# A change to a kernel

A Trainium2 kernel in raw Bass. Each change is traced through the code before it is run; then its result is given, and at the end why.

## The inputs

From the reference program:

~~~python
kernel_name = 'mk_perceiver_d2_seqx_r4_4dc64f'
~~~

The reference program's inputs, by name, type and shape:

~~~text
x: float32 [16, 64, 256]
ctx_1024: float32 [16, 1601, 256]
L0_xattn_Wq: float32 [256, 256]
L0_xattn_bq: float32 [256]
L0_xattn_Wk: float32 [256, 256]
L0_xattn_bk: float32 [256]
L0_xattn_Wv: float32 [256, 256]
L0_xattn_bv: float32 [256]
L0_attn_in_proj_w: float32 [1024, 256]
L0_attn_in_proj_b: float32 [1024]
L0_attn_conv_w: float32 [512, 1, 4]
L0_attn_conv_b: float32 [512]
L0_attn_x_proj_w: float32 [48, 512]
L0_attn_dt_proj_w: float32 [512, 16]
L0_attn_dt_proj_b: float32 [512]
L0_attn_A_log: float32 [512, 16]
L0_attn_D_param: float32 [512]
L0_attn_out_proj_w: float32 [256, 512]
L0_attn_out_proj_b: float32 [256]
L0_ffn_W_fc: float32 [1024, 256]
L0_ffn_W_proj: float32 [256, 1024]
L1_xattn_Wq: float32 [256, 256]
L1_xattn_bq: float32 [256]
L1_xattn_Wk: float32 [256, 256]
L1_xattn_bk: float32 [256]
L1_xattn_Wv: float32 [256, 256]
L1_xattn_bv: float32 [256]
L1_xattn_Wo: float32 [256, 256]
L1_xattn_bo: float32 [256]
L1_attn_Wq: float32 [256, 256]
L1_attn_bq: float32 [256]
L1_attn_Wk: float32 [256, 256]
L1_attn_bk: float32 [256]
L1_attn_Wv: float32 [256, 256]
L1_attn_bv: float32 [256]
L1_attn_Wo: float32 [256, 256]
L1_attn_bo: float32 [256]
L1_attn_Wtq: float32 [2, 256]
L1_attn_btq: float32 [2]
L1_attn_Wfq: float32 [256, 2]
L1_attn_bfq: float32 [256]
L1_ffn_gate_w: float32 [256, 8]
L1_ffn_gate_b: float32 [8]
L1_ffn_w1: float32 [8, 256, 256]
L1_ffn_b1: float32 [8, 256]
L1_ffn_w2: float32 [8, 256, 256]
L1_ffn_b2: float32 [8, 256]
~~~

## The kernel

This version passes the check below. Parts that the changes do not touch are left out, as marked.

~~~python
from contextlib import ExitStack
import numpy as np
import concourse.bass as bass
from concourse import mybir
F32 = mybir.dt.float32
F32R = mybir.dt.float32r
BF16 = mybir.dt.bfloat16
U32 = mybir.dt.uint32
ALU = mybir.AluOpType
ACT = mybir.ActivationFunctionType
AX = mybir.AxisListType
P = 128
B, L, D = 16, 64, 256
LK = 1601
TOK = B * L
TILES = TOK // P
KD = D // P
HALF = 512
# ... lines 19 to 28 left out
H, DH = 16, 16
# ... lines 30 to 44 left out
    def sb(name, shape, dt=F32):
        return ctx.enter_context(nc.sbuf_tensor(name, shape, dt))
    def ps(name, shape=(P, HALF), dt=F32):
        return ctx.enter_context(nc.psum_tensor(name, list(shape), dt))
    def sem(name):
        return ctx.enter_context(nc.semaphore(name))
# ... lines 51 to 54 left out
def rowvec(k, name):
    return k.rows[:, ROWV[name], :]
# ... lines 57 to 65 left out
def load_rest(e, k, i, r):
    for rows in (slice(0, 64), slice(64, REST)):
        e.dma_start(k.cR[r][rows, :, :], k.ctx[2 * i:2 * i + 2, MAIN + rows.start:MAIN + rows.stop, :].rearrange("b p d -> p b d")
# ... lines 69 to 83 left out
def cross_attention(nc, k, first_loads, columns, constants, loads):
    scale = 1.0 / float(D) ** 0.5
    with ExitStack() as ctx:
        sb, ps, sem = tools(nc, ctx)
# ... lines 88 to 93 left out
        qkT = sb("qkT", [P, KD, TOK])
# ... lines 95 to 103 left out
        on = sb("on", [P, D])
        onT = sb("onT", [P, KD, P])
        S = ps("S", [P, 4 * HALF])
# ... lines 107 to 352 left out
        def _(e):
            def keep_turned():
                e.wait_ge(s_fold, 1)
                e.activation(wqT[:, :, 0:D], O[:, :].rearrange("p (c n) -> p c n", c=KD), ACT.Copy).then_inc(s_fs, 1)
            def keep_bias():
                e.wait_ge(s_fold, 2)
                e.activation(qcol, tps[1][:, 0:KD], ACT.Copy).then_inc(s_fs, 1)
            def keep_fold():
                e.wait_ge(s_fold, 3)
                e.activation(wqk[:, :, :], tps[0][:, :].rearrange("p (c n) -> p c n", c=KD), ACT.Copy).then_inc(s_fs, 1)
# ... lines 363 to 377 left out
            def move_normed(n):
                e.wait_ge(s_tn, n + 1)
                src = (bank[0], bank[1], tps[0][:, :], tps[1][:, :])[n]
                e.activation(k.xT[:, :, 2 * n * P:(2 * n + 2) * P].rearrange("p c (u n) -> p c u n", u=2),
                             src.rearrange("p (u c n) -> p c u n", u=2, c=KD), ACT.Copy).then_inc(s_xT, 1)
# ... lines 383 to 386 left out
            def move_first(g, src):
                a, u = GROUPS[g][0] * P, len(GROUPS[g])
                e.wait_ge(s_t0, g + 1)
                e.activation(k.xT[:, :, a:a + u * P].rearrange("p c (u n) -> p c u n", u=u),
                             src.rearrange("p (u c n) -> p c u n", u=u, c=KD), ACT.Copy).then_inc(s_e0, 1)
# ... lines 392 to 412 left out
            for i in range(1, TILES + 2):
                if i >= 2:
# ... lines 415 to 417 left out
                    e.activation(onT[:, :, :], X[:, 0:D].rearrange("p (c n) -> p c n", c=KD), ACT.Copy
# ... lines 419 to 437 left out
        def _(e):
# ... lines 439 to 486 left out
            def evacuate(i, g):
# ... lines 488 to 491 left out
                rows = n_keys(c0)
                e.tensor_copy(pT[0:rows, c0:c0 + n, :],
                              tps[g % 2][0:rows, 0:n * P].rearrange("p (c n) -> p c n", n=P)).then_inc(s_te, 1)
# ... lines 495 to 578 left out
def load_states(e, m, g):
    h = UNITS[2 * g // DS][0]
    n = 2 * g % DS
    rows = m.b_dram[h, n:n + 2, :].rearrange("n t -> (n t)")
    e.dma_start(m.bs[g % SLOTS][:, :, :].rearrange("p n t -> p (n t)"),
                rows.unsqueeze(0).to_broadcast([P, 2 * HALF])).then_inc(m.s_bs[g % SLOTS], 16)
def mamba(nc, k, m, loads):
    with ExitStack() as ctx:
        sb, ps, sem = tools(nc, ctx)
# ... lines 588 to 592 left out
        S = [k.xn[:, 4:8, :].rearrange("p t d -> p (t d)")] + [k.w_in[:, i, :] for i in range(2)]
# ... lines 594 to 596 left out
        T = ps("T", [P, 2 * HALF])
# ... lines 598 to 664 left out
        def _(e):
            loads(e)
            for h in range(2):
# ... lines 668 to 671 left out
                e.dma_start(m.b_dram[h], m.rows[B_AT:B_AT + DS, h * HALF:(h + 1) * HALF]).then_inc(s_bd, 16)
# ... lines 673 to 721 left out
        def _(e):
# ... lines 723 to 746 left out
            def keep_rows(h):
                e.wait_ge(s_fp, pe_at["xj", h])
                e.activation(m.rows[:, h * HALF:(h + 1) * HALF], xq[h], ACT.Copy).then_inc(s_fa, 1)
# ... lines 750 to 819 left out
            def weigh(s, b):
# ... lines 821 to 823 left out
                for q in (2 * b, 2 * b + 1):
                    if q < 3 or not on_dve(s):
                        i = e.activation(weighed[s % 2][:, q * Q:(q + 1) * Q], T[:, q * Q:(q + 1) * Q], ACT.Copy,
# ... lines 827 to 829 left out
            e.activation(qT, Y[:, 0:HALF], ACT.Copy).then_inc(s_wt, 1)
            e.wait_ge(s_fp, pe_at["wT", 1])
            e.activation(kTb[:, :, 0:D], Y[:, HALF:2 * HALF].rearrange("p (c n) -> p c n", c=KD), ACT.Copy).then_inc(s_wt, 1)
            e.wait_ge(s_fp, pe_at["vo", 0])
            e.activation(vT, T[:, HALF:2 * HALF], ACT.Copy).then_inc(s_vo, 1)
# ... lines 835 to 838 left out
            e.activation(k.w5[0][:, :, :], qk[:, :, 0:D], ACT.Copy)
            e.activation(k.w5v[:, :, D + 2], qk[:, :, D], ACT.Copy)
            e.activation(k.bq5[:, :], Y[:, qk_at:qk_at + KD], ACT.Copy)
            e.activation(k.btq[:, 2:3], Y[:, qk_at + KD:qk_at + KD + 1], ACT.Copy).then_inc(s_qt, 1)
            e.wait_ge(s_fp, pe_at["vo", 1])
            e.activation(k.wfq[0:1, :], spare[0:1, 0:D], ACT.Copy)
            e.activation(k.w5v[:, :, 0:D], T[:, HALF:2 * HALF].rearrange("p (c n) -> p c n", c=KD), ACT.Copy).then_inc(s_vo, 1)
# ... lines 846 to 864 left out
        def _(e):
# ... lines 866 to 880 left out
            def keep_rows():
                e.wait_ge(s_fp, pe_at["xj", 1])
                e.tensor_copy(m.rows[:, HALF:2 * HALF], xq[1]).then_inc(s_xe, 1)
# ... lines 884 to 980 left out
        def _(e):
# ... lines 982 to 1038 left out
            def dt_proj(h):
# ... lines 1040 to 1045 left out
                for c in range(CH):
                    at = slice(2 * DS * c, 2 * DS * c + DTR)
                    i = e.matmul(dq[c], k.w_dt[at, :], m.rows[at, h * HALF:(h + 1) * HALF], start=True, stop=True)
# ... lines 1049 to 1063 left out
            e.wait_ge(k.s_w5, k.n_w5)
# ... lines 1065 to 1072 left out
            for t in range(TILES):
                i = e.transpose(T[:, t * 2 * DS:(t + 1) * 2 * DS], m.rows[32:64, t * P:(t + 1) * P], k.ident[32:64, 32:64])
# ... lines 1075 to 1135 left out
SPAN = 32
HC = H * SPAN // P
LEAD = 3
def ffn_and_heads(nc, k):
    beta, thr, spikes = 0.9, 1.0, 5
    scale = float(DH) ** -0.5
    with ExitStack() as ctx:
        sb, ps, sem = tools(nc, ctx)
# ... lines 1144 to 1173 left out
        on = sb("hon", [P, D])
# ... lines 1175 to 1179 left out
        S = k.banks
        T = [ps(f"hT{i}") for i in range(2)]
# ... lines 1182 to 1229 left out
        pe_steps = [("out", 2), ("t2", 0), ("t2", 1), *fc(0), ("t2", 2), ("out", 3), ("cb", 0), ("pr", 0), ("kp", 0),
                    ("cb", 1), *fc(1), ("t2", 3), ("vp", 0), ("pr", 1), *fc(2), ("t3", 0), ("kp", 1), ("pr", 2), *fc(3), ("t3", 1),
                    ("pr", 3), ("vp", 1), ("t3", 2), ("kp", 2), ("vp", 2), ("kp", 3), ("vp", 3), ("t3", 3),
                    ("qp",), ("row",), ("qk", 0), ("sum",), ("reT",), ("sumsq",), ("qk", 1), ("pf", 0), ("pf", 1)]
        ac_steps = [("r2", 1), ("x2", 0), ("x2", 1), ("r2", 2), *sq(0), ("x2", 2), ("cv", 0), ("r2", 3), ("y", 0),
                    *sq(1), ("r3", 0), ("x2", 3), ("v", 0), ("y", 1), *sq(2), ("x3", 0), ("r3", 1), ("y", 2), *sq(3), ("x3", 1),
                    ("r3", 2), ("y", 3), ("v", 1), ("x3", 2), ("v", 2), ("v", 3), ("r3", 3), ("x3", 3),
                    ("nrm",), ("qk", 0), ("reT",), ("qk", 1), ("std",)]
# ... lines 1238 to 1259 left out
        def _(e):
# ... lines 1261 to 1371 left out
            def scores(t, part):
# ... lines 1373 to 1380 left out
                for c in range(HC):
                    for j in (part, part + 2):
                        rows, h = slice(j * SPAN, j * SPAN + DH), j * HC + c
                        for b in range(2):
                            i = e.matmul(S[t % 2][64 * b:64 * b + 64, h * L:(h + 1) * L], qT[t % 4][rows, c, 64 * b:64 * b + 64],
                                         kT[t % 4][rows, c, 64 * b:64 * b + 64], start=part == 0 and c == 0, stop=False,
# ... lines 1387 to 1475 left out
            def phases(g):
                e.wait_ge(k.s_w5, k.n_w5)
# ... lines 1478 to 1492 left out
            def turn_phases():
# ... lines 1494 to 1497 left out
                done(j, "reT")
            def project_turned(g):
                ac("reT")
                for u in range(2):
                    t = 2 * g + u
                    j = e.matmul((ROW, QK[0])[g][:, u * D:(u + 1) * D], k.reT[:, t * P:(t + 1) * P], k.wfq[:, :],
# ... lines 1504 to 1576 left out
        def _(e):
# ... lines 1578 to 1584 left out
            def move_turned2(q):
                pe("t2", q)
                done(e.activation(k.xT[:, :, 2 * q * P:(2 * q + 2) * P].rearrange("p c (u n) -> p c u n", u=2),
                                  normed[q][:, :].rearrange("p (u c n) -> p c u n", u=2, c=KD), ACT.Copy), "x2", q)
# ... lines 1589 to 1599 left out
            def move_y(q):
# ... lines 1601 to 1603 left out
                done(e.activation(y[q % 2][:, :], yp[q % 2], ACT.Copy), "y", q)
            def move_values(p):
# ... lines 1606 to 1608 left out
                done(e.activation(k.vx[:, 2 * p:2 * p + 2, :, 0:DH], T[0][:, :].rearrange("p (u h d) -> p u h d", u=2, d=DH),
                                  ACT.Copy), "v", p)
# ... lines 1611 to 1614 left out
            def move_normed3(q):
                pe("t3", q)
                done(e.activation(k.xT[:, :, 2 * q * P:(2 * q + 2) * P].rearrange("p c (u n) -> p c u n", u=2),
                                  T[0][:, :].rearrange("p (u c n) -> p c u n", u=2, c=KD), ACT.Copy), "x3", q)
            def move_turned(t, g):
# ... lines 1620 to 1622 left out
                e.activation(pT[:, 4 * g:4 * g + 4, :], T[0][:, :].rearrange("p (u n) -> p u n", n=P), ACT.Copy
                             ).then_inc(s_te, 1)
            def move_out(t):
# ... lines 1626 to 1628 left out
                e.activation(onT[:, :, :], T[1][:, 0:D].rearrange("p (c n) -> p c n", c=KD), ACT.Copy).then_inc(s_oe, 1)
            def move_rotated(t, part):
# ... lines 1631 to 1634 left out
                e.activation(dst[:, :, :], T[1][:, :].rearrange("p (c n) -> p c n", n=P), ACT.Copy
# ... lines 1636 to 1643 left out
            def move_normed(n):
                e.wait_ge(s_tx, n + 1)
                e.activation(k.xT[:, :, 2 * n * P:(2 * n + 2) * P].rearrange("p c (u n) -> p c u n", u=2),
                             (O if n == 3 else T[1])[:, :].rearrange("p (u c n) -> p c u n", u=2, c=KD), ACT.Copy
# ... lines 1648 to 1652 left out
                    root(0)
                if tile(i - 2):
                    move_out(i - 2)
                if tile(i - 1):
                    move_turned(i - 1, 1)
                if tile(i + 2):
                    move_rotated(i + 2, 0)
                if i == 2:
                    root3(3)
                if tile(i):
                    exponentials(i)
                if tile(i + 2):
                    move_rotated(i + 2, 1)
                if i in (1, 5):
                    e.activation(warm[:, :], k.ident[:, 0:1], ACT.Sqrt)
                if i in (6, 7):
                    move_normed(i - 6)
            def move_phase(m):
                pe("qk", m)
                done(e.activation(k.w_in[:, m, 0:HALF], QK[m], ACT.Identity, bias=k.bq5[:, m:m + 1]), "qk", m)
            root2(1)
            move_turned2(0)
            move_turned2(1)
            root2(2)
            squares(0)
            move_turned2(2)
            pe("cb", 0)
            done(e.activation(bvT[:, :, :], X[:, 0:D].rearrange("p (c n) -> p c n", c=KD), ACT.Copy), "cv", 0)
            root2(3)
            move_y(0)
            squares(1)
            root3(0)
            move_turned2(3)
            move_values(0)
            move_y(1)
            squares(2)
            move_normed3(0)
            root3(1)
            move_y(2)
            squares(3)
            move_rotated(0, 0)
            move_normed3(1)
            root3(2)
            move_y(3)
            move_rotated(0, 1)
            move_rotated(1, 0)
            move_values(1)
            move_rotated(1, 1)
            move_normed3(2)
            step(0)
            move_values(2)
            move_values(3)
            step(1)
            step(2)
            move_normed3(3)
            for i in range(3, TILES + 1):
                step(i)
            ve("nrm2")
            done(e.activation(k.nrm[:, 1, first], k.nrm[:, 0, first], ACT.Sqrt), "nrm")
# ... lines 1712 to 1718 stand in the diff
            done(e.activation(std, var, ACT.Sqrt), "std")
            move_normed(2)
# ... lines 1721 to 1726 stand in the diff
            for r in range(2):
                e.memset(rot[r][:, :, DH:SPAN], 0.0).then_inc(s_z, 1)
            e.wait_ge(s_fp, pe_at["out", 3])
            for r in range(2):
                e.memset(v2[r][:, :, :, :, :], 0.0).then_inc(s_z, 1)
            hd = DH // 2
            sn = [k.trig[:, 1, i * hd:(i + 1) * hd].unsqueeze(1).to_broadcast([P, 2 * H, hd]) for i in range(2)]
            e.wait_ge(k.s_w4, k.n_w4)
            cs = k.trig[:, 0, :].unsqueeze(1).to_broadcast([P, 2 * H, DH])
            def turn_pairs(t):
                e.wait_ge(s_b, t + 1)
                e.wait_ge(s_fv, ve_at["k", t // 2])
                if t >= LEAD:
                    e.wait_ge(s_v2, t - LEAD + 1)
                if t >= 2:
                    e.wait_ge(s_rt, t - 1)
                e.tensor_tensor(t1[t % 2][:, :, :], k.qkb[:, t, :, :], cs, ALU.mult)
                e.tensor_tensor(t2[t % 2][:, :, 0:hd], k.qkb[:, t, :, hd:DH], sn[0], ALU.mult)
                e.tensor_tensor(t2[t % 2][:, :, hd:DH], k.qkb[:, t, :, 0:hd], sn[1], ALU.mult).then_inc(s_sn, 1)
            def spread_values(t):
                e.wait_ge(s_sn, min(t + LEAD, TILES))
                e.wait_ge(k.s_vs[t // 2 % 2], 32 * (t // 4 + 1))
                if t >= 2:
                    e.wait_ge(s_pv, t - 1)
                for u in range(2):
                    rows = slice(64 * u, 64 * u + 64)
                    for b in range(2):
                        src = (k.vx if b == u else k.vs)[rows, t, :, :].rearrange("p (h w) d -> p h w d", w=2)
                        j = e.tensor_copy(v2[t % 2][rows, :, b, u, :], src[:, :, u, :])
                j.then_inc(s_v2, 1)
            for t in range(LEAD):
                turn_pairs(t)
            for t in range(TILES):
                spread_values(t)
                if tile(t + LEAD):
                    turn_pairs(t + LEAD)
        @block.vector
        def _(e):
            bias = rowvec(k, "bq4").rearrange("p (h d) -> p h d", d=DH)
            e.wait_ge(k.s_w4, k.n_w4)
            pe = lambda *name: e.wait_ge(s_fp, pe_at[name])
            ac = lambda *name: e.wait_ge(s_fa, ac_at[name])
            own = lambda *name: e.wait_ge(s_fv, ve_at[name])
            def done(ins, *name):
                mark(ins, ve_at, "ve", s_fv, *name)
            def residual2(g):
                if g > 1:
                    pe("out", g)
                x = k.x[:, 2 * g:2 * g + 2, :].rearrange("p t d -> p (t d)")
                done(e.tensor_tensor(x, x, fp[1] if g == 1 else normed[g][:, :], ALU.add), "rs", g)
                own("rs", g)
                for t in (2 * g, 2 * g + 1):
                    j = tile_stats(e, k, t)
                done(j, "st2", g)
            def deviations2(q):
                ts = slice(2 * q, 2 * q + 2)
                own("st2", q)
                for t in (2 * q, 2 * q + 1):
                    j = e.bn_aggr(mv2[:, t, :], k.stats[:, t, :])
# ... lines 1786 to 2053 left out
def phase_and_experts(nc, k, out):
    scale = 1.0 / float(D) ** 0.5
    n_pairs = float(L * L)
    with ExitStack() as ctx:
        sb, ps, sem = tools(nc, ctx)
# ... lines 2059 to 2077 left out
        reT = k.reT
# ... lines 2079 to 2089 left out
        BK = [ps(f"BK{i}") for i in range(8)]
        HB, OB = BK[0:2], BK[2:4]
# ... lines 2092 to 2094 left out
        RE = 4
# ... lines 2096 to 2130 left out
        pe_steps = [("scores", 0), ("v", 0, 0), ("pT", 0), ("v", 0, 1), ("pv", 0, 0), ("pv", 0, 1), ("qk", 0), ("qp",),
                    ("qk", 1), ("row",), ("v", 1, 0), ("sum",), ("v", 1, 1), ("sumsq",), ("scores", 1), ("reT",),
                    ("pT", 1), ("pf", 0), ("pf", 1), ("pv", 1, 0), ("pv", 1, 1)]
        ac_steps = [("exp0", 0), ("exp", 0), ("v", 0, 0), ("pT", 0), ("v", 0, 1), ("qk", 0), ("qk", 1), ("nrm",),
                    ("v", 1, 0), ("v", 1, 1), ("std",), ("reT",), ("exp0", 1), ("exp", 1), ("pT", 1)]
# ... lines 2136 to 2167 left out
        def _(e):
# ... lines 2169 to 2171 left out
            def phases(g):
                ve("masked", 0)
                for t in (HT + 2 * g, HT + 2 * g + 1):
                    for c in range(KD):
                        i = e.matmul(BK[SUMS][:, 3 * t:3 * t + 3], k.xT[:, c, t * P:(t + 1) * P], k.w5v[:, c, D:D + 3],
# ... lines 2177 to 2179 left out
            def project(m):
                for c in range(KD):
                    i = e.matmul(BK[QK[m]][:, :], k.w5[0][:, c, m * P:(m + 1) * P], k.xT[:, c, HALF:TOK], start=c == 0, stop=c == 1)
                done(i, "qk", m)
            def spread_rows():
                ve("diag")
                done(e.matmul(BK[ROW][:, :], k.same_batch[:, :], diag.rearrange("p g t n -> p (g t n)"), start=True, stop=True),
                     "row")
            def batch_sum():
                ve("rowsum")
                done(e.matmul(BK[SUMS][:, 64:64 + HT], k.same_batch[:, :], rowsum[:, half(1)], start=True, stop=True), "sum")
            def batch_squares():
                ve("rowsq")
                done(e.matmul(BK[SUMS][:, 128:128 + HT], k.same_batch[:, :], rowsq[:, half(1)], start=True, stop=True), "sumsq")
            def scores(h):
                if h:
                    ac("v", 1, 1)
                for u, t in enumerate(tiles_of(h)):
                    for c in range(KD):
                        for b in range(2):
                            q = slice(t * P + 64 * b, t * P + 64 * b + 64)
                            i = e.matmul(BK[SC[h]][64 * b:64 * b + 64, u * L:(u + 1) * L], qT[:, c, q],
# ... lines 2202 to 2204 left out
            def turn_phases():
                ve("re")
                ac("v", 1, 0)
                for u, t in enumerate(tiles_of(1)):
                    i = e.transpose(BK[RE][0:5, u * P:(u + 1) * P], re[:, t, :], k.ident[:, :])
                done(i, "reT")
            def values(h, g, parts=(0, 1)):
                if h:
                    ac("qk", g)
                for u in parts:
                    t = HT * h + 2 * g + u
                    for c in range(KD):
                        i = e.matmul(BK[VB[h][g]][:, u * D:(u + 1) * D], k.xT[:, c, t * P:(t + 1) * P], k.w5v[:, c, 0:D],
# ... lines 2218 to 2220 left out
            def project_phase(g):
                ac("reT")
                if g:
                    ve("var")
                for u in range(2):
                    t = HT + 2 * g + u
                    i = e.matmul(BK[PF[g]][:, u * D:(u + 1) * D], reT[:, t * P:(t + 1) * P], k.wfq[:, :], start=True, stop=True)
                done(i, "pf", g)
            def turn(h):
# ... lines 2230 to 2232 left out
                for u, t in enumerate(tiles_of(h)):
                    i = e.transpose(BK[PT[h]][:, u * P:(u + 1) * P], pb[:, t, :], k.ident[:, :])
                done(i, "pT", h)
            def weigh(h, g):
# ... lines 2237 to 2240 left out
                for u in range(2):
                    t = HT * h + 2 * g + u
                    i = e.matmul(BK[PV[h][g]][:, u * D:(u + 1) * D], pT[:, t, :], v[:, t, :], start=True, stop=True)
                done(i, "pv", h, g)
            def turn_normed(h, g):
                e.wait_ge(s_xn, HT * h + 2 * g + 2)
                for u in range(2):
                    for c in range(KD):
                        i = e.transpose(BK[XN[h][g]][:, (2 * u + c) * P:(2 * u + c + 1) * P],
                                        k.xn[:, HT * h + 2 * g + u, c * P:(c + 1) * P], k.ident[:, :])
                i.then_inc(s_tp, 1)
            def scores_of_experts(h, g):
# ... lines 2253 to 2256 left out
                for u in (2 * g, 2 * g + 1):
                    t = HT * h + u
                    for c in range(KD):
                        i = e.matmul(BK[GATE[h]][:, u * E:(u + 1) * E], k.xT[:, c, t * P:(t + 1) * P], k.wg[:, c, :],
# ... lines 2261 to 2291 left out
            def turn_shares(h):
# ... lines 2293 to 2297 left out
                for u, t in enumerate(tiles_of(h)):
                    i = e.transpose(BK[CB[h]][0:E, u * P:(u + 1) * P], comb[:, t, :], k.ident[:, :])
                i.then_inc(s_cp, 1)
            def first_shares(h, g):
# ... lines 2302 to 2306 left out
                for u in range(2):
                    i = e.matmul(BK[SH[h][g]][:, u * D:(u + 1) * D], combT[h][:, (2 * g + u) * P:(2 * g + u + 1) * P],
# ... lines 2309 to 2347 left out
            values(1, 1, [1])
            first_shares(0, 1)
            batch_squares()
            output(0)
            scores(1)
            hidden(2)
            turn_phases()
            output(1)
            hidden(3)
            turn(1)
            project_phase(0)
            output(2)
            project_phase(1)
            hidden(4)
            weigh(1, 0)
            weigh(1, 1)
            output(3)
            hidden(5)
            output(4)
            hidden(6)
            output(5)
            turn_normed(1, 0)
            turn_normed(1, 1)
            hidden(7)
            scores_of_experts(1, 0)
            output(6, [0])
            scores_of_experts(1, 1)
            output(6, [1])
            hidden(8)
            turn_shares(1)
            output(7)
            first_shares(1, 0)
            hidden(9)
            first_shares(1, 1)
            for n in range(8, 2 * E):
                output(n)
                if n + 2 < 2 * E:
                    hidden(n + 2)
        @block.scalar
        def _(e):
            done = lambda ins, *name: mark(ins, ac_at, "ac", s_ac, *name)
            pe = lambda *name: e.wait_ge(s_pe, pe_at[name])
            ve = lambda *name: e.wait_ge(s_ve, ve_at[name])
            def large(j):
                e.wait_ge(k.s_w[j % SLOTS_W], 16 * (j // SLOTS_W + 1))
                e.activation(k.w_hi[j // 2][:, j % 2, :, :], k.raw[j % SLOTS_W][:, :, :], ACT.Copy).then_inc(s_hi, 1)
            def move(m):
                pe("qk", m)
                done(e.activation(qT[:, m, HALF:TOK], BK[QK[m]][:, :], ACT.Identity, bias=k.bq5[:, m:m + 1]), "qk", m)
            def move_values(h, g):
                pe("v", h, g)
                t = HT * h + 2 * g
                done(e.activation(flat(v[:, t:t + 2, :]), BK[VB[h][g]][:, :], ACT.Copy), "v", h, g)
            def norms():
                ve("nrm2")
                done(e.activation(nrm[:, 1, half(1)], nrm[:, 0, half(1)], ACT.Sqrt), "nrm")
            def spread():
                ve("var")
# ... lines 2406 to 2412 stand in the diff
                for b in range(2):
                    rows = slice(64 * b, 64 * b + 64)
                    done(e.activation(pb[rows, half(h), 64 * b:64 * b + 64], sm[rows, half(h), :], ACT.Exp, scale=scale),
                         ("exp0", "exp")[b], h)
            def move_probabilities(h):
                pe("pT", h)
                done(e.activation(pT[:, half(h), :], BK[PT[h]][:, :].rearrange("p (t n) -> p t n", n=P), ACT.Copy), "pT", h)
            def move_normed(h):
                for part in ("hi", "all"):
                    for g in range(2):
                        e.wait_ge(s_tp, 2 * h + g + 1)
                        t = HT * h + 2 * g
                        dst = (k.x_hi if part == "hi" else k.xT)[:, :, t * P:(t + 2) * P]
                        e.activation(dst.rearrange("p c (u n) -> p c u n", u=2),
                                     BK[XN[h][g]][:, :].rearrange("p (u c n) -> p c u n", u=2, c=KD), ACT.Copy).then_inc(s_xh, 1)
            def root(h):
                e.wait_ge(s_ln, 3 * h + 2)
                e.activation(sd[:, half(h)], veps[:, half(h)], ACT.Sqrt).then_inc(s_sd, 1)
            def rectify(n):
                h, x = divmod(n, E)
                for m in range(KD):
                    e.wait_ge(s_h, 2 * n + m + 1)
                    if n >= 1:
                        e.wait_ge(s_l, 2 * (n - 1) + m + 1)
                    if n >= 2:
                        e.wait_ge(s_o, 2 * n)
                    for dst in (hid[m][:, :], h_hi[n % 2][:, m, :]):
                        i = e.activation(dst, HB[m][:, :], ACT.Relu, bias=col(k, "b1", 2 * x + m))
                    i.then_inc(s_r, 1)
            def shares_across(h):
                e.wait_ge(s_cp, h + 1)
                e.activation(combT[h], BK[CB[h]][0:E, :], ACT.Copy).then_inc(s_ct, 1)
            e.activation(warm[:, :], k.ident[:, 0:1], ACT.Exp)
            exponentials(0)
            move_values(0, 0)
            move_probabilities(0)
            move_values(0, 1)
            e.activation(warm[:, :], k.ident[:, 0:1], ACT.Sqrt)
            large(0)
            large(1)
            large(2)
            large(3)
            root(0)
            move(0)
            move_normed(0)
            move(1)
            norms()
            rectify(0)
            large(4)
            rectify(1)
            move_values(1, 0)
            shares_across(0)
            move_values(1, 1)
            large(5)
            large(6)
            large(7)
            spread()
            move_phases()
            rectify(2)
            exponentials(1)
            large(8)
            rectify(3)
            move_probabilities(1)
            large(9)
            large(10)
            rectify(4)
            large(11)
            rectify(5)
            large(12)
            large(13)
            root(1)
            rectify(6)
            large(14)
            move_normed(1)
            large(15)
            rectify(7)
            rectify(8)
            shares_across(1)
            for n in range(9, 2 * E):
# ... lines 2492 to 2497 stand in the diff
                e.wait_ge(s_hi, j + 1)
                e.tensor_tensor(k.w_lo[j // 2][:, j % 2, :, :], k.raw[j % SLOTS_W][:, :, :],
                                k.w_hi[j // 2][:, j % 2, :, :].bitcast(F32), ALU.subtract).then_inc(s_lp, 1)
        @block.vector
        def _(e):
            pe = lambda *name: e.wait_ge(s_pe, pe_at[name])
            ac = lambda *name: e.wait_ge(s_ac, ac_at[name])
            def done(ins, *name):
                mark(ins, ve_at, "ve", s_ve, *name)
            def chain(ins, *name):
                done(ins, *name)
                e.wait_ge(s_ve, ve_at[name])
            def small_part(j):
                e.wait_ge(s_hi, j + 1)
                e.tensor_tensor(k.w_lo[j // 2][:, j % 2, :, :], k.raw[j % SLOTS_W][:, :, :],
                                k.w_hi[j // 2][:, j % 2, :, :].bitcast(F32), ALU.subtract).then_inc(s_lo, 1)
            wide = lambda a: a.unsqueeze(2).to_broadcast([P, HT, L])
            def phases():
                hs = half(1)
                pe("qp")
                chain(e.tensor_tensor(qp[:, hs, :], BK[SUMS][:, 3 * HT:6 * HT].rearrange("p (t g) -> p t g", g=3),
                                      k.btq[:, :].unsqueeze(1).to_broadcast([P, HT, 3]), ALU.add), "qp")
                chain(e.tensor_tensor(qsq[:, hs, :], qp[:, hs, 0:2], qp[:, hs, 0:2], ALU.mult), "qsq")
                done(e.tensor_tensor(nrm[:, 0, hs], qsq[:, hs, 0], qsq[:, hs, 1], ALU.add), "nrm2")
                for g in range(2):
                    i = e.tensor_tensor(diag[:, g], wide(qp[:, hs, g]),
                                        k.diag64[:, :].unsqueeze(1).to_broadcast([P, HT, L]), ALU.mult)
                done(i, "diag")
            def distances():
                hs = half(1)
                pe("row")
                for g in range(2):
                    i = e.tensor_tensor(dd[:, g], wide(qp[:, hs, g]),
                                        BK[ROW][:, g * HT * L:(g + 1) * HT * L].rearrange("p (t n) -> p t n", n=L), ALU.subtract)
                chain(i, "dd")
                chain(e.tensor_tensor(dq, dd, dd, ALU.mult), "dq")
                chain(e.tensor_tensor(dist[:, hs, :], dq[:, 0], dq[:, 1], ALU.add), "dist")
                done(e.reduce_sum(rowsum[:, hs], dist[:, hs, :], AX.X), "rowsum")
            def spreads():
                hs = half(1)
                ac("nrm")
                chain(e.tensor_scalar(nrm[:, 0, hs], nrm[:, 1, hs], 1e-12, None, ALU.max), "nrmx")
                chain(e.reciprocal(nrm[:, 1, hs], nrm[:, 0, hs]), "nri")
                done(e.scalar_tensor_tensor(re[:, hs, 1:3], qp[:, hs, 0:2], 0.1,
                                            nrm[:, 1, hs].unsqueeze(2).to_broadcast([P, HT, 2]), ALU.mult, ALU.mult), "re")
                pe("sum")
                chain(e.tensor_scalar(mean[:, hs], BK[SUMS][:, 64:64 + HT], 1.0 / n_pairs, None, ALU.mult), "mean")
                chain(e.tensor_tensor(dev[:, hs, :], dist[:, hs, :], wide(mean[:, hs]), ALU.subtract), "dev")
                chain(e.tensor_tensor(dev[:, hs, :], dev[:, hs, :], dev[:, hs, :], ALU.mult), "devsq")
                done(e.reduce_sum(rowsq[:, hs], dev[:, hs, :], AX.X), "rowsq")
            def masks():
                hs = half(1)
                o, a = ok[1][:, :, :], ady[:, :, :]
                chain(e.tensor_scalar(a, dd[:, 1], -4096.0, None, ALU.mult), "ady0")
                chain(e.scalar_tensor_tensor(a, dd[:, 1], 4096.0, a, ALU.mult, ALU.max), "ady")
                pe("sumsq")
                e.wait_ge(s_ve, ve_at["rowsq",])
                done(e.tensor_scalar(var[:, hs], BK[SUMS][:, 128:128 + HT], 1.0 / (n_pairs - 1.0), None, ALU.mult), "var")
                chain(e.scalar_tensor_tensor(o, dd[:, 0], -1.0, a, ALU.mult, ALU.is_le), "ok")
# ... lines 2557 to 2568 left out
            def shift(h):
                hs = half(h)
                pe("scores", h)
                for u, t in enumerate(tiles_of(h)):
                    i = e.scalar_tensor_tensor(sm[:, t, :], BK[SC[h]][:, u * L:(u + 1) * L], qp[:, t, 2:3], ok[h][:, u, :],
# ... lines 2574 to 2580 left out
            def denominators(h):
                ac("exp", h)
                ts = half(h)
                for b in range(2):
                    rows = slice(64 * b, 64 * b + 64)
                    i = e.reduce_sum(tot[rows, ts], pb[rows, ts, 64 * b:64 * b + 64], AX.X)
                chain(i, "den", h)
                done(e.reciprocal(ri[:, ts], tot[:, ts]), "ri", h)
            def add_phases(g):
# ... lines 2590 to 2592 left out
                done(e.tensor_tensor(x, x, BK[PF[g]][:, :], ALU.add), "pf", g)
            def residuals(h, g):
# ... lines 2595 to 2598 left out
                for u in range(2):
                    t = HT * h + 2 * g + u
                    i = e.scalar_tensor_tensor(k.x[:, t, :], BK[PV[h][g]][:, u * D:(u + 1) * D], ri[:, t:t + 1], k.x[:, t, :],
# ... lines 2602 to 2626 left out
            def choose(h):
# ... lines 2628 to 2633 left out
                then(e.tensor_tensor(score[:, hs, :], BK[GATE[h]][:, 0:HT * E].rearrange("p (t x) -> p t x", x=E),
# ... lines 2635 to 2658 left out
            def add_shares(h):
                for g in range(2):
# ... lines 2661 to 2666 left out
                    e.tensor_tensor(x, x, BK[SH[h][g]][:, :], ALU.add).then_inc((s_a, s_b1)[h], 1)
# ... lines 2668 to 2687 left out
            small_part(0)
            rest_of_normed(0)
            small_part(1)
            distances()
            rest_of_hidden(0)
            choose(0)
            rest_of_hidden(1)
            spreads()
            add_shares(0)
            masks()
            add_output(0)
            rest_of_hidden(2)
            shift(1)
            add_normed()
            add_output(1)
            rest_of_hidden(3)
            denominators(1)
            add_phases(0)
            add_output(2)
            add_phases(1)
            rest_of_hidden(4)
            residuals(1, 0)
            residuals(1, 1)
            add_output(3)
            rest_of_hidden(5)
            add_output(4)
            normalise(1)
            rest_of_hidden(6)
            add_output(5)
            rest_of_hidden(7)
            rest_of_normed(1)
            choose(1)
            add_output(6)
            rest_of_hidden(8)
            add_output(7)
            rest_of_hidden(9)
            add_shares(1)
            for n in range(8, 2 * E):
                add_output(n)
                if n + 2 < 2 * E:
                    rest_of_hidden(n + 2)
def perceiver(nc, t, out):
    with ExitStack() as ctx:
        sb, ps, sem = tools(nc, ctx)
        k = Names()
        k.ctx, k.ctxT = t["ctx"], t["ctxT"]
        k.x = sb("x", [P, TILES, D])
        k.xn = sb("xn", [P, TILES, D])
        k.xT = sb("xT", [P, KD, TOK])
        k.ident = sb("ident", [P, P])
        k.cols = sb("cols", [P, NCOLS])
        k.rows = sb("rows", [P, NROWS, D])
        k.b_dram = nc.dram_tensor("b_rows", (2, DS, HALF), F32, kind="Internal").ap()
        k.trig = sb("trig", [P, 2, DH])
        k.causal = sb("causal", [P, L])
        k.masked16 = sb("masked16", [P, L], BF16)
        k.ident16 = sb("ident16", [P, P], BF16)
        k.same_batch = sb("same_batch", [P, P])
# ... lines 2746 to 2758 stand in the diff
        k.n_w4 = 16 * (5 + KD)
        k.s_w2 = sem("s_w2")
        k.n_w2 = 16 * 7 + 1
        k.s_ws = sem("s_ws")
        k.s_wi = sem("s_wi")
        k.s_out = sem("s_out")
        k.s_bv = sem("s_bv")
        k.s_rows, k.s_const, k.s_w0, k.s_wv = (sem(n) for n in ("s_rows", "s_const", "s_w0", "s_wv"))
        k.s_x = [sem(f"s_x{i}") for i in range(len(FIRST))]
        k.s_d0 = sem("s_d0")
        k.n_ident = k.n_const = 5 + 3 + 3 + E
        k.n_w0 = 48
        k.w_in = sb("w_in", [P, KD, 2 * DI])
        k.xz = sb("xz", [P, 2, HALF])
        k.w_xp = sb("w_xp", [P, CH, P])
        k.w_dt = sb("w_dt", [P, P])
        k.w_out = sb("w_out", [P, CH, D])
        ctx1 = ctx.enter_context(ExitStack())
        sb1, _, _ = tools(nc, ctx1)
        k.wq0, k.wk0T, k.wv0 = (sb1(n, [P, KD, D]) for n in ("wq0", "wk0T", "wv0"))
        k.cT = [sb1(f"cT{r}", [P, 2, KD, LK]) for r in range(2)]
        k.cN = [sb1(f"cN{r}", [P, 2, ROWS, D]) for r in range(2)]
        k.cR = [sb1(f"cR{r}", [REST, 2, D]) for r in range(2)]
        k.s_dR = [sem(f"a_dR{r}") for r in range(2)]
        k.w_v0 = t["wv0"]
        k.s_dT = [sem(f"a_dT{r}") for r in range(2)]
        k.s_dN = [sem(f"a_dN{r}") for r in range(2)]
        def load_vectors(e, a, b, s):
            e.dma_start(k.rows[:, a:b, :].rearrange("p r d -> p (r d)"),
                        t["rows"][a:b].rearrange("r d -> (r d)").unsqueeze(0).to_broadcast([P, (b - a) * D])
                        ).then_inc(s, 16)
        def early_loads(e):
            e.dma_start(k.w_in[:, :, :], t["w_in"].rearrange("(c p) n -> p c n", p=P)).then_inc(k.s_wi, 16)
            e.dma_start(k.w_xp[:, :, 0:DTR + DS], t["w_xp"][:, 0:DTR + DS].rearrange("(c p) n -> p c n", p=P)
                        ).then_inc(k.s_w2, 16)
            e.dma_start(k.w_xp[:, :, C_AT:C_AT + DS], t["w_xp"][:, DTR + DS:DTR + 2 * DS].rearrange("(c p) n -> p c n", p=P)
                        ).then_inc(k.s_w2, 16)
            for c in range(CH):
                e.dma_start(k.w_dt[2 * DS * c:2 * DS * c + DTR, :], t["w_dt"][:, c * P:(c + 1) * P]).then_inc(k.s_w2, 16)
            e.dma_start(k.w_out[:, :, :], t["w_out"].rearrange("(c p) n -> p c n", p=P)).then_inc(k.s_w2, 16)
            load_vectors(e, 1, NROWS, k.s_rows)
            e.dma_start(k.trig[:, :, :], t["trig"]).then_inc(k.s_w4, 16)
            e.dma_start(k.wfq[1:3, :], t["wfq"]).then_inc(k.s_w5, 16)
            e.dma_start(k.wfq[3:5, :], t["rows"][ROWV["bo5"]:ROWV["bfq"] + 1]).then_inc(k.s_w5, 16)
            e.dma_start(k.btq[:, 0:2], t["btq"].unsqueeze(0).to_broadcast([P, 2])).then_inc(k.s_w5, 16)
            e.dma_start(k.wg[:, :, :], t["wg"].rearrange("(c p) n -> p c n", p=P)).then_inc(k.s_w6, 16)
            e.dma_start(k.gateb[:, :], t["gateb"].unsqueeze(0).to_broadcast([P, E])).then_inc(k.s_w6, 16)
            e.dma_start(k.b2[:, :], t["b2"]).then_inc(k.s_w6, 16)
        def first_loads(e):
            tiles = t["x"].rearrange("b l d -> (b l) d").rearrange("(t p) d -> p t d", p=P)
            def load_tokens(f):
                ts = slice(FIRST[f][0], FIRST[f][-1] + 1)
                e.dma_start(k.x[:, ts, :], tiles[:, ts, :]).then_inc(k.s_x[f], 16)
            load_tokens(0)
            for n, w in (("wq0", k.wq0), ("wk0T", k.wk0T)):
                e.dma_start(w[:, :, :], t[n].rearrange("(c p) n -> p c n", p=P)).then_inc(k.s_w0, 16)
            load_columns(e, k, 0, 0, slice(0, 2 * HALF), k.s_d0)
            load_tokens(1)
            load_columns(e, k, 0, 0, slice(2 * HALF, LK))
            load_tokens(2)
            load_columns(e, k, 1, 1)
            load_vectors(e, 0, 1, k.s_bv)
        def columns(e):
            e.dma_start(k.cols[:, :], t["cols"]).then_inc(k.s_w0, 16)
        def constants(e):
            n = 0
            def chain(ins):
                nonlocal n
                n += 1
                ins.then_inc(k.s_const, 1)
                e.wait_ge(k.s_const, n)
            def keep(m, op, fill, base, pattern, mult):
                chain(e.affine_select(out=m, in_=m, compare_op=op, fill=fill, base=base,
                                      pattern=pattern, channel_multiplier=mult))
            chain(e.memset(k.ident[:, :], 0.0))
            keep(k.ident[:, :], ALU.not_equal, 1.0, 0, [[-1, P]], 1)
            for a in (80, 112):
                i = e.memset(k.w_xp[:, :, a:a + DS], 0.0)
            i.then_inc(k.s_w2, 1)
            chain(e.memset(k.causal[:, :], 1.0))
            for b in range(2):
                keep(k.causal[64 * b:64 * b + 64, :], ALU.is_ge, 0.0, 0, [[-1, L]], 1)
            chain(e.memset(k.diag64[:, :], 0.0))
            for b in range(2):
                keep(k.diag64[64 * b:64 * b + 64, :], ALU.not_equal, 1.0, 0, [[-1, L]], 1)
            chain(e.memset(k.same_batch[:, :], 0.0))
            for b in range(2):
# ... lines 2846 to 2851 stand in the diff
        sb4, sb3 = (tools(nc, c)[0] for c in (ctx4, ctx3))
        k.w5v = sb4("w5v", [P, KD, D + 3])
        k.w5 = [k.w5v[:, :, 0:D] if i == 2 else sb4(f"w5{i}", [P, KD, D]) for i in range(4)]
        k.qp = sb4("qp", [P, TILES, 3])
        k.qsq = sb4("qsq", [P, TILES, 2])
        k.bq5 = sb4("bq5", [P, KD])
        k.re = sb4("re", [P, TILES, 5])
# ... lines 2859 to 2865 stand in the diff
        k.w4 = [sb3(f"w4{i}", [P, KD, D]) for i in range(4)]
        k.c0T = sb3("c0T", [P, KD, TOK])
        k.w_fc = sb3("w_fc", [P, KD, FF])
        k.w_pr = sb3("w_pr", [P, FM, D])
        def late_weights(e):
            e.dma_start(k.w_fc[:, :, :], t["w_fc"].rearrange("(c p) n -> p c n", p=P)).then_inc(k.s_w3, 16)
            e.dma_start(k.w_pr[:, :, :], t["w_pr"].rearrange("(c p) n -> p c n", p=P)).then_inc(k.s_w3, 16)
            for i in range(4):
                e.dma_start(k.w4[i][:, :, :], t[f"w4{i}"].rearrange("(c p) n -> p c n", p=P)).then_inc(k.s_w4, 16)
            e.dma_start(k.w5v[:, :, D:D + 2], t["wtq"].rearrange("(c p) n -> p c n", p=P)).then_inc(k.s_w5, 16)
            for i in range(4):
                e.dma_start(k.w5[i][:, :, :], t[f"w5{i}"].rearrange("(c p) n -> p c n", p=P)).then_inc(k.s_w5, 16)
            for c in range(KD):
                e.dma_start(k.c0T[:, c, :].rearrange("p (b n) -> p b n", n=L),
                            t["ctxT"][:, c * P:(c + 1) * P, 0:L].rearrange("b p n -> p b n")).then_inc(k.s_w4, 16)
        k.mv2 = sb3("mv2", [P, TILES, 2])
        k.veps2, k.sd2 = (sb3(n, [P, TILES]) for n in ("veps2", "sd2"))
        k.gated = sb3("gated", [P, CH, HALF])
        pctx = ctx.enter_context(ExitStack())
        _, ps, _ = tools(nc, pctx)
        k.banks = [ps(f"hS{i}", [P, 2 * HALF]) for i in range(2)]
        with ExitStack() as mctx:
            sb, _, _ = tools(nc, mctx)
            m = Names()
            m.b_dram = k.b_dram
            m.rows = k.xn[:, 0:4, :].rearrange("p t d -> p (t d)")
            m.u, m.sres, m.delta, m.du = (sb(n, [P, CH, TOK]) for n in ("u", "sres", "delta", "du"))
            m.diagD = sb("diagD", [P, CH, P])
            m.negA = sb("negA", [P, CH, DS])
            m.bs = [sb(f"bs{i}", [P, 2, HALF]) for i in range(SLOTS)]
            m.s_bs = [sem(f"n_bs{i}") for i in range(SLOTS)]
            mamba(nc, k, m, late_weights)
        with ExitStack() as wctx:
            sb, _, _ = tools(nc, wctx)
            k.qkb = sb("qkb", [P, TILES, 2 * H, DH])
            k.vx = sb("vx", [P, TILES, H, DV])
            k.vs = sb("vs", [P, TILES, H, DV])
            k.s_vs = [sem(f"s_vs{p}") for p in range(2)]
            ffn_and_heads(nc, k)
        pctx.close()
        ctx3.close()
        with ExitStack() as ectx:
            sb, _, _ = tools(nc, ectx)
            k.w_experts = (t["w1"], t["w2"])
            k.raw = [sb(f"raw_w{r}", [P, KD, D]) for r in range(SLOTS_W)]
            k.w_hi = [sb(f"w_hi{x}", [P, 2, KD, D], F32R) for x in range(E)]
            k.w_lo = [sb(f"w_lo{x}", [P, 2, KD, D], F32R) for x in range(E)]
            k.x_hi, k.x_lo = (sb(n, [P, KD, TOK], F32R) for n in ("x_hi", "x_lo"))
            k.s_w = [sem(f"e_w{i}") for i in range(SLOTS_W)]
            phase_and_experts(nc, k, out)
def rotary():
    half = DH // 2
    inv = (1.0 / 10000.0 ** (np.arange(half, dtype=np.float32) / half)).astype(np.float32)
    ang = np.arange(L, dtype=np.float32)[:, None] * inv[None, :]
    cos, sin = np.cos(ang), np.sin(ang)
    table = np.stack([np.concatenate([cos, cos], 1), np.concatenate([-sin, sin], 1)], 1)
    return np.concatenate([table, table], 0).astype(np.float32)
def layout(inputs):
    a = {n: np.asarray(v) for n, v in inputs.items()}
    T = np.transpose
# ... lines 2926 to 2933 left out
    rows = [a[n] for n in ("L0_xattn_bv", "L0_attn_out_proj_b", "L1_xattn_bq", "L1_xattn_bk", "L1_xattn_bv",
                           "L1_xattn_bo", "L1_attn_bv", "L1_attn_bo", "L1_attn_bfq")]
    return {
        "x": a["x"], "ctx": a["ctx_1024"], "ctxT": T(a["ctx_1024"], (0, 2, 1)),
        "cols": np.concatenate(cols, axis=1), "rows": np.stack(rows),
# ... lines 2939 to 2943 left out
        "wtq": T(a["L1_attn_Wtq"]), "wfq": T(a["L1_attn_Wfq"]), "btq": a["L1_attn_btq"],
# ... lines 2945 to 2961 left out
~~~

## The check

Each version is built for the chip and then run in the instruction-level simulator with its race detector on. The run must end, and the outputs must be finite and agree with the reference within bounds. A version can fail by a data race, a semaphore race, a deadlock, NaN or inf, wrong values, a read of memory that it has not written, or a refusal by the build. The simulator fills memory that was never written with NaN and refuses most reads of bytes that still belong to an earlier tile.

## Change 1, to the kernel above

~~~diff
--- before.py
+++ after.py
@@ -1712,7 +1712,7 @@
             move_phase(0)
             step(TILES + 1)
             pe("reT")
-            done(e.activation(k.reT[:, 0:HALF], T[0][0:5, :], ACT.Copy), "reT")
+            done(e.activation(k.reT[0:5, 0:HALF], T[0][0:5, :], ACT.Copy), "reT")
             root(1)
             move_phase(1)
             ve("var")
@@ -1721,6 +1721,7 @@
             move_normed(3)
         @block.gpsimd
         def _(e):
+            e.memset(k.reT[:, 0:HALF], 0.0)
             e.memset(k.vx[:, :, :, DH:DV], 1.0).then_inc(s_z, 1)
             for c, a in ((0, 1.0), (3, 1.0), (4, 0.1)):
                 e.memset(k.re[:, :, c], a)
@@ -2406,7 +2407,7 @@
                 done(e.activation(std[:, half(1)], var[:, half(1)], ACT.Sqrt), "std")
             def move_phases():
                 pe("reT")
-                done(e.activation(reT[:, HALF:TOK], BK[RE][0:5, :], ACT.Copy), "reT")
+                done(e.activation(reT[0:5, HALF:TOK], BK[RE][0:5, :], ACT.Copy), "reT")
             def exponentials(h):
                 ve("sub", h)
                 e.wait_ge(s_z, h + 1)
@@ -2492,6 +2493,7 @@
                 rectify(n)
         @block.gpsimd
         def _(e):
+            e.memset(reT[:, HALF:TOK], 0.0)
             for h in range(2):
                 e.memset(pb[:, HT * h:HT * (h + 1), :], 0.0).then_inc(s_z, 1)
             for j in range(ON_DVE, 2 * E):
@@ -2746,13 +2748,13 @@
         k.diag64 = sb("diag64", [P, L])
         k.iota8 = sb("iota8", [P, E])
         k.stats = sb("stats", [P, TILES, 6])
-        k.wfq = sb("wfq", [5, D])
+        k.wfq = sb("wfq", [P, D])
         k.btq = sb("btq", [P, 3])
         k.wg = sb("wg", [P, KD, E])
         k.gateb = sb("gateb", [P, E])
         k.b2 = sb("b2", [E, D])
         k.s_w5, k.s_w6 = sem("s_w5"), sem("s_w6")
-        k.n_w5 = 16 * 8
+        k.n_w5 = 16 * 8 + 1
         k.n_w6 = 16 * 3
         k.s_w3, k.s_w4 = sem("s_w3"), sem("s_w4")
         k.n_w3 = 32
@@ -2846,6 +2848,7 @@
                 chain(e.memset(k.same_batch[64 * b:64 * b + 64, 64 * b:64 * b + 64], 1.0))
             for i in range(E):
                 chain(e.memset(k.iota8[:, i:i + 1], float(i)))
+            e.memset(k.wfq[:, :], 0.0).then_inc(k.s_w5, 1)
         cross_attention(nc, k, first_loads, columns, constants, early_loads)
         ctx1.close()
         ctx4, ctx3 = (ctx.enter_context(ExitStack()) for _ in range(2))
@@ -2859,7 +2862,7 @@
         k.nrm = sb4("nrm", [P, 2, TILES])
         k.small = sb4("small", [P, 8, TILES])
         k.shares = k.w_out[:, :, :].rearrange("p (m a) n -> p m (a n)", a=2)
-        k.reT = k.rows[0:5, 0:4, :].rearrange("p r d -> p (r d)")
+        k.reT = k.rows[:, 0:4, :].rearrange("p r d -> p (r d)")
         k.dist = k.rows[:, 4:6, :].rearrange("p r d -> p (r d)").rearrange("p (t n) -> p t n", n=L)
         k.dev, k.sm = (k.xz[:, i, :].rearrange("p (t n) -> p t n", n=L) for i in range(2))
         k.ok = k.w_xp[:, :, 0:L]
~~~

### Trace

1. The hunks, in the diff's order.
   - Hunk 1: the ScalarE write of the first `reT` half is narrowed to `k.reT[0:5, 0:HALF]`; the source stays `T[0][0:5, :]`.
   - Hunk 2: the gpsimd block of `ffn_and_heads` gains `e.memset(k.reT[:, 0:HALF], 0.0)` as its first instruction, with no increment.
   - Hunk 3: the ScalarE write in `move_phases` is narrowed to `reT[0:5, HALF:TOK]`.
   - Hunk 4: the gpsimd block of `phase_and_experts` gains `e.memset(reT[:, HALF:TOK], 0.0)` ahead of the `pb` memsets.
   - Hunk 5: `k.wfq` goes from `[5, D]` to `[P, D]`, and `k.n_w5` from 128 to 129.
   - Hunk 6: `constants` ends with `e.memset(k.wfq[:, :], 0.0).then_inc(k.s_w5, 1)`.
   - Hunk 7: `k.reT` covers all 128 partitions of `k.rows[:, 0:4, :]`.

2. Shapes and space. `e.matmul(..., k.reT[:, t * P:(t + 1) * P], k.wfq[:, :], ...)` now contracts over 128 partitions on both operands. For t=0 the stationary operand is [128, 128] and the moving one is [128, 256], so the output [128, 256] fp32 is 1 KiB of a bank. Both operands start at partition 0. A `[5, D]` tile already reserved 1 KiB on every partition, so the space does not grow. Partitions 5 to 127 add 0 times 0 if both memsets hold, and the arithmetic is then unchanged.

3. First half of `reT`: is ScalarE's write ordered after the gpsimd memset?
   - ScalarE runs `pe("reT")` before writing. PE's `reT` transposes read `k.re`, whose columns 0, 3 and 4 are written by gpsimd in `e.memset(k.re[:, :, c], a)`, after the new memset in the same queue.
   - These `re` memsets carry no increment either; the later `rot` and `v2` memsets do, on `s_z`. Each Q7 core takes its instructions in order over its own partitions, so a later memset's completion covers the earlier ones.
   - PE's wait itself lies in lines 1494 to 1497, left out. Any order that makes the `re` constants safe to read also covers the new memset. Nothing printed points to a fault here.

4. First half of `reT`: are the overwritten bytes still needed? HALF is 512 and D is 256, so columns 0 to 511 are rows 0 and 1 of `k.rows`. By `layout` these are `L0_xattn_bv` and `L0_attn_out_proj_b`. The printed ffn vector code reads `rowvec(k, "bq4")`, which is row 2 by the order of `layout`. `residual2` adds no row vector. No printed reader of row 0 or 1 remains in that stage; lines 1786 to 2053 are left out.

5. Second half of `reT`. Columns 512 to 1023 are rows 2 and 3, which hold `bq4` and its neighbour.
   - Their printed use is in the ffn stage, before this block. The memset was placed in the later stage, which fits that use.
   - On gpsimd the order is: reT memset, pb memset with `s_z` 1, pb memset with `s_z` 2. After a warm-up activation ScalarE runs `exponentials(0)`, which holds `e.wait_ge(s_z, h + 1)`, that is 1. Its `move_phases()` comes much later in the same program.
   - PE reads `reT` only after `ac("reT")`. That chain closes the memset against both the write and the read.

6. The count of `s_w5`. Early DMAs: `wfq[1:3]`, `wfq[3:5]` and `btq`, giving 48. Late DMAs: `w5v` once and `w5` four times, giving 80. With the memset the total is 48 + 80 + 1 = 129, equal to `k.n_w5`. A wait for 129 needs every increment, so the printed full-total waits cannot be met by a mixed subset. `s_w2` already mixes seven DMAs with one compute increment in `16 * 7 + 1`. No deadlock follows from the number.

7. The writers of `wfq`: what orders the new memset against the DMAs?
   - The memset writes partitions 0 to 127, columns 0 to 255.
   - `early_loads` contains `e.dma_start(k.wfq[1:3, :], t["wfq"])` and `e.dma_start(k.wfq[3:5, :], t["rows"][ROWV["bo5"]:ROWV["bfq"] + 1])`. Both write partitions inside the memset's range, so four partitions have two writers.
   - Nothing inside `early_loads` waits: its lines are only `dma_start` calls. The one signal of the memset is +1 on `s_w5`, and the printed waits on that semaphore ask for `k.n_w5`, which also counts these DMAs. A wait for 129 comes after both writers and orders neither before the other.

8. Could `s_const` order them? The chain reaches 2 for `ident`, 5 for `causal`, 8 for `diag64`, 11 for `same_batch` and 11 + E for `iota8`, which equals `5 + 3 + 3 + E`. The wfq memset comes after the last chained memset and does not raise `s_const`. A DMA issuer that had waited for the full `s_const` would still not know of the memset.

9. Could queue order close it? `constants` uses `affine_select` and memset, and both it and `early_loads` are passed into `cross_attention`; the call sites are left out.
   - If the loads go out from another engine, the engines are independent and only a semaphore orders them.
   - If they go out from the same queue after `constants`, the wfq memset is the only instruction there not followed by a wait or a later chained instruction. By the Trainium skill's account the sequencer waits for earlier engine instructions only to be dispatched, not completed, so a race detector likely takes no order from issue order alone.
   - An unseen later gpsimd instruction, waited for by the load issuer, could order them. No printed line shows one.

10. The existing memset in `constants` gives a comparison. The `w_xp` memset covers columns from 80 and 112, while the DMAs fill `0:DTR + DS` and from `C_AT`. With disjoint columns that pair needs no order, only the total `n_w2`. The wfq memset copies the +1 pattern, but its range overlaps the DMA destinations.

11. The remaining writer of `wfq`: `e.activation(k.wfq[0:1, :], spare[0:1, 0:D], ACT.Copy)` in `mamba` feeds partition 0. It follows `pe_at["vo", 1]`, and PE in that stage has `e.wait_ge(k.s_w5, k.n_w5)`, which includes the memset. Whether that wait precedes `vo` 1 is not fully printed. The stage also follows the one that ran `constants`.

12. Weighing. The `reT` memsets, the shapes and the count of 129 hold on the printed lines. The overlap of the wfq memset with the two early wfq DMAs has no printed order, and the only shared semaphore counts both. A race detector would be expected to report two unordered writes to partitions 1 to 4. If the memset landed last, those rows would be zeroed and the values wrong, but the race is met first. The doubt is in the left-out call sites, which might hold an ordering wait.

Verdict before the run: it fails with a data race (chance of passing: 27 in 100).

### Result

The version failed with a data race.

~~~text
RaceCondition: Single-core race (core 0)
WRITE(wfq) without proper synchronization with prior op WRITE(wfq) which is Pool instruction #27, but this WRITE is only synchronized with Pool instructions through #26. The current op is SDMA packets on HWDGE queue of SP (qSPDynamicHW) engines 0,1 (#50 on engine 0).
Prior Instruction I-907 :  PL Memset wait:S[s_const]>=19 out=[dt.float32@wfq_set:[[256, 128], [1, 256]]] mode=Const constant=0  update:S[s_w5]++1
Current Instruction I-114 :  SP DMACopy out=[dt.float32@wfq_set+256:[[256, 2], [1, 256]]] in=[dt.float32@in_wfq_set:[[256, 2], [1, 256]]] queue=qSPDynamicHW mode=Copy oob_is_err=True cce_op=AluOpType.bypass single_packet=False ant_dge_precooked=True  update:S[s_w5]+=16
~~~

## Trying a fix

Step 7 found this pair, and step 8 the gap: Pool #27 waits for `s_const` 19 and then clears `wfq`, while the SP copy into row 1 is ordered only through #26, the last chained `iota8` memset. A repair can put the memset inside what the likely left-out `n_const` wait counts.

~~~diff
--- before.py
+++ after.py
@@ -2755,5 +2755,5 @@
         k.b2 = sb("b2", [E, D])
         k.s_w5, k.s_w6 = sem("s_w5"), sem("s_w6")
-        k.n_w5 = 16 * 8 + 1
+        k.n_w5 = 16 * 8
         k.n_w6 = 16 * 3
         k.s_w3, k.s_w4 = sem("s_w3"), sem("s_w4")
@@ -2769,5 +2769,5 @@
         k.s_x = [sem(f"s_x{i}") for i in range(len(FIRST))]
         k.s_d0 = sem("s_d0")
-        k.n_ident = k.n_const = 5 + 3 + 3 + E
+        k.n_ident = k.n_const = 5 + 3 + 3 + 1 + E
         k.n_w0 = 48
         k.w_in = sb("w_in", [P, KD, 2 * DI])
@@ -2847,7 +2847,7 @@
             for b in range(2):
                 chain(e.memset(k.same_batch[64 * b:64 * b + 64, 64 * b:64 * b + 64], 1.0))
+            chain(e.memset(k.wfq[:, :], 0.0))
             for i in range(E):
                 chain(e.memset(k.iota8[:, i:i + 1], float(i)))
-            e.memset(k.wfq[:, :], 0.0).then_inc(k.s_w5, 1)
         cross_attention(nc, k, first_loads, columns, constants, early_loads)
         ctx1.close()
~~~

The memset becomes chained increment 12, before `iota8`, and the total is 20, so the edge that reached #26 now reaches past it and both `wfq` copies follow. `s_w5` returns to eight DMAs, 128, and its waits cover the memset through those copies. The risks are a literal `s_const` count in left-out lines and a hidden race of the early `reT` memset with a left-out reader of rows 0 or 1. Chance of passing: 77 in 100.

The patched version passed the check.

The run confirms that no race or wrong value remains in the simulator; the patched version was not run on a chip. The patch cures the fault. Pool now waits for the `wfq` memset before `iota8`, and any wait for the full `s_const` covers it too. "row 1" is short: the copy writes rows 1 and 2. Which wait orders SP was a guess at left-out lines. A wait for the memset in `early_loads`, before both `wfq` copies, would also do.

## Why change 1 failed

The deciding rule is in the Trainium skill's architecture overview: engines run in parallel and synchronise only through semaphores. A total that counts both writers orders neither before the other. Before the change `wfq` had no memset, and its printed writers kept to separate partitions: ScalarE 0, the two DMAs 1 to 4. A chip is exposed too: a memset that lands last would zero rows of `wfq` (not run).

The trace in hindsight. The forecast was right. Step 7 decided it, and step 8 agrees with the message, with E = 8.

Step 10 rested on values not printed: "disjoint columns" needs `DTR`, `DS` and `C_AT`. Step 9 left the DMA's engine open; the message settles it as SP, and no hidden wait covered the memset. Steps 3, 4 and 11 also leaned on left-out lines; the patched version keeps those accesses, and the simulator met no race there.

To carry over. When a memset is added to a tile that DMAs partly fill, check that a wait, direct or through a later instruction, orders the memset before the issue of each DMA that writes any of the same bytes. Counting both on one semaphore that only the reader waits for orders the reader, not the two writers.
